# A change to a kernel

A Trainium2 kernel in raw Bass. Each change is traced through the code before it is run; then its result is given, and at the end why.

## The inputs

From the reference program:

~~~python
kernel_name = 'mk_dlrm_tower_d1_rec_r8_0fd68d'
~~~

The reference program's inputs, by name, type and shape:

~~~text
dense_ctx: float32 [512, 16]
ids: int32 [512, 32]
tbl_0: float32 [1000, 64]
tbl_1: float32 [1000, 64]
tbl_2: float32 [1000, 64]
tbl_3: float32 [12500, 64]
tbl_4: float32 [125000, 64]
tbl_5: float32 [12500, 64]
tbl_6: float32 [12500, 64]
tbl_7: float32 [1250, 64]
tbl_8: float32 [12500, 64]
tbl_9: float32 [12500, 64]
tbl_10: float32 [12500, 64]
tbl_11: float32 [12500, 64]
tbl_12: float32 [12500, 64]
tbl_13: float32 [12500, 64]
tbl_14: float32 [125000, 64]
tbl_15: float32 [1000, 64]
tbl_16: float32 [1000, 64]
tbl_17: float32 [12500, 64]
tbl_18: float32 [1250, 64]
tbl_19: float32 [12500, 64]
tbl_20: float32 [1250, 64]
tbl_21: float32 [12500, 64]
tbl_22: float32 [12500, 64]
tbl_23: float32 [1250, 64]
tbl_24: float32 [12500, 64]
tbl_25: float32 [1000, 64]
tbl_26: float32 [1000, 64]
tbl_27: float32 [1000, 64]
tbl_28: float32 [1000, 64]
tbl_29: float32 [1000, 64]
tbl_30: float32 [12500, 64]
tbl_31: float32 [12500, 64]
W_top1: float32 [512, 512]
b_top1: float32 [512]
W_top2: float32 [512, 256]
b_top2: float32 [256]
W_top3: float32 [256, 1]
L0_rec_kernel: float32 [64, 496, 64]
~~~

## The kernel

This version passes the check below. Lines that stand in the diff are not repeated here, as marked.

~~~python
import concourse.bass as bass
# ... lines 2 to 12 stand in the diff
RELU = mybir.ActivationFunctionType.Relu
P = 128
FEATURES, EMB, BATCH = 32, 64, 512
BTILES = BATCH // P
COUPLES = FEATURES // 2
# ... lines 18 to 94 stand in the diff
            return ctx.enter_context(nc.sbuf_tensor(name, shape, dt))
        def sem(name):
            return ctx.enter_context(nc.semaphore(name))
# ... lines 98 to 112 stand in the diff
        z_t = late[:, 0, :, :]
        dense_sb = late[:, 1, :, :]
        w1_sb = late[:, 2, :, :]
        b1_sb = sb("b1_sb", [P, H1T])
        w2_sb = sb("w2_sb", [P, H1T, H2])
        b2_sb = sb("b2_sb", [P, H2T])
# ... lines 119 to 134 stand in the diff
        weights_in = sem("weights_in")
        zeroed = sem("zeroed")
# ... lines 137 to 162 stand in the diff
        z_copied = sem("z_copied")
        h1_sum = sem("h1_sum")
        h1_ready = sem("h1_ready")
        h2_sum = sem("h2_sum")
        h2_ready = sem("h2_ready")
        y_sum = sem("y_sum")
        y_ready = sem("y_ready")
        y_out = sem("y_out")
        block = ctx.enter_context(nc.Block())
        @block.gpsimd
        def _(pool):
# ... lines 174 to 323 stand in the diff
                nc.scalar.activation(h1_t[:, n, :], bil[:, n // 2, n % 2, :], RELU,
                                     bias=b1_sb[:, n:n + 1]).then_inc(h1_ready, 1)
            for n in range(H2T):
                act.wait_ge(h2_sum, n + 1)
                nc.scalar.activation(h2_t[:, n, :], bil[:, 2, n, :], RELU,
                                     bias=b2_sb[:, n:n + 1]).then_inc(h2_ready, 1)
            act.wait_ge(y_sum, 1)
            nc.scalar.activation(y_sb[:, :], t_ps[:, 0:P], COPY).then_inc(y_ready, 1)
        @block.vector
        def _(dve):
            nc.vector.memset(ident[:, :], 0.0).then_inc(zeroed, 1)
            nc.vector.memset(pick[:, :], 0.0).then_inc(pick_zeroed, 1)
# ... lines 336 to 538 stand in the diff
            for n in range(H1T):
                nc.tensor.matmul(bil[:, n // 2, n % 2, :], w1_sb[:, BLOCKS - 1, n * P:(n + 1) * P],
                                 z_t[:, BLOCKS - 1, :], start=False, stop=True).then_inc(h1_sum, 1)
            for n in range(H1T):
                pe.wait_ge(h1_ready, n + 1)
                for m in range(H2T):
                    last = nc.tensor.matmul(bil[:, 2, m, :], w2_sb[:, n, m * P:(m + 1) * P], h1_t[:, n, :],
                                            start=(n == 0), stop=(n == H1T - 1))
                    if n == H1T - 1:
                        last.then_inc(h2_sum, 1)
            for m in range(H2T):
                pe.wait_ge(h2_ready, m + 1)
                for c in range(BTILES):
                    last = nc.tensor.matmul(
                        t_ps[c * STRIP:(c + 1) * STRIP, 0:P], w3_sb[:, m, :], h2_t[:, m, c * P:(c + 1) * P],
                        start=(m == 0), stop=(m == H2T - 1), tile_position=(0, c * STRIP))
            last.then_inc(y_sum, 1)
def kernel(**inputs):
    import numpy as np
    import concourse.bacc as bacc
# ... lines 559 to 595 stand in the diff
        "w1": w1_rows.transpose(1, 0, 2),
        "b1": np.asarray(inputs["b_top1"]).reshape(H1T, P).T,
        "w2": np.asarray(inputs["W_top2"]).reshape(H1T, P, H2).transpose(1, 0, 2),
        "b2": np.asarray(inputs["b_top2"]).reshape(H2T, P).T,
        "w3": w3,
    }
    nc = bacc.Bacc("TRN2", target_bir_lowering=False, num_devices=1)
    aps = {}
    for name in list(arrays):
        array = np.ascontiguousarray(arrays.pop(name))
        arrays[name + "_dram"] = array
        aps[name] = nc.dram_tensor(name + "_dram", array.shape, mybir.dt.from_np(array.dtype),
                                   kind="ExternalInput").ap()
    out = nc.dram_tensor("out_dram", (BATCH, 1), F32, kind="ExternalOutput").ap()
    build(nc, aps["ids"], aps["ids_hot"], [aps[f"tbl_{n}"] for n in ORDER], aps["kpairs"], aps["dense_rows"],
          aps["w1"], aps["b1"], aps["w2"], aps["b2"], aps["w3"], out.rearrange("(c b) o -> c (b o)", b=P))
    result = run_bass_kernel_spmd(nc, [arrays], core_ids=[0])
    return result.results[0]["out_dram"]
~~~

## The check

Each version is built for the chip and then run in the instruction-level simulator with its race detector on. The run must end, and the outputs must be finite and agree with the reference within bounds. A version can fail by a data race, a semaphore race, a deadlock, NaN or inf, wrong values, a read of memory that it has not written, or a refusal by the build. The simulator fills memory that was never written with NaN and refuses most reads of bytes that still belong to an earlier tile.

## Change 1, to the kernel above

~~~diff
--- before.py
+++ after.py
@@ -2,11 +2,9 @@
 from concourse import mybir
 from contextlib import ExitStack
 F32 = mybir.dt.float32
-F32R = mybir.dt.float32r
 I32 = mybir.dt.int32
 MULT = mybir.AluOpType.mult
 ADD = mybir.AluOpType.add
-SUB = mybir.AluOpType.subtract
 IS_EQUAL = mybir.AluOpType.is_equal
 NOT_EQUAL = mybir.AluOpType.not_equal
 COPY = mybir.ActivationFunctionType.Copy
@@ -18,77 +16,54 @@
 TABLE_ROWS = (1000, 1000, 1000, 12500, 125000, 12500, 12500, 1250, 12500, 12500, 12500, 12500, 12500, 12500,
               125000, 1000, 1000, 12500, 1250, 12500, 1250, 12500, 12500, 1250, 12500, 1000, 1000, 1000, 1000,
               1000, 12500, 12500)
-HOT_COUPLES = (0, 2)
-DUPLICATED = 4
-GATHERED = tuple(k for k in range(COUPLES) if k not in HOT_COUPLES)
-EARLY_FEATURES = [j for j in range(DUPLICATED) if j // 2 in GATHERED]
-ITEMS = [("feature", j) for j in EARLY_FEATURES] + [("couple", k) for k in GATHERED if 2 * k >= DUPLICATED]
-HOT = 2 * len(HOT_COUPLES)
+HOT = (0, 1, 3)
+GATHERED = tuple(c for c in range(COUPLES) if c not in HOT)
 HOT_ROWS = 1000
 HOT_CHUNKS = 8
 HOT_PARTS = HOT_ROWS // HOT_CHUNKS
-HOT_FEATURES = [n for n in range(FEATURES) if TABLE_ROWS[n] == HOT_ROWS][:HOT]
+HOT_SPRAYED = HOT_PARTS // 16 * 16
+HOT_FEATURES = [n for n in range(FEATURES) if TABLE_ROWS[n] == HOT_ROWS][:2 * len(HOT)]
 COLD_FEATURES = [n for n in range(FEATURES) if n not in HOT_FEATURES]
-ORDER = [HOT_FEATURES[2 * HOT_COUPLES.index(k) + h] if k in HOT_COUPLES else
-         COLD_FEATURES[2 * GATHERED.index(k) + h] for k in range(COUPLES) for h in range(2)]
-TILES = [(j, m) for j in range(1, FEATURES) for m in range((j + 1) // 2)]
-NTILES = len(TILES)
-ROUND = 4
-ROUNDS = NTILES // ROUND
-STEPS = NTILES // 2
-CHUNK = 16
-CHUNKS = NTILES // CHUNK
-CHUNK_ROUNDS = CHUNK // ROUND
-BLOCK_ROUNDS = P // (2 * ROUND)
-BLOCKS = ROUNDS // BLOCK_ROUNDS
+ORDER = [HOT_FEATURES[2 * HOT.index(c) + h] if c in HOT else COLD_FEATURES[2 * GATHERED.index(c) + h]
+         for c in range(COUPLES) for h in range(2)]
+STEPS = []
+for _c in range(COUPLES):
+    STEPS += [(_c, _m) for _m in range(_c)]
+    if _c % 2:
+        STEPS.append((_c, None))
+NSTEPS = len(STEPS)
+FIRST_STEP = [min((g for g, (c, m) in enumerate(STEPS) if c == k), default=0) for k in range(COUPLES)]
+CHUNK = 8
+CHUNKS = NSTEPS // CHUNK
+GROUP = 4
+GROUPS = NSTEPS // GROUP
+BLOCK_ROUNDS = 16
+BLOCKS = 4
+BLOCK_GROUPS = GROUPS // BLOCKS
 STRIP = 32
 PAIRS = FEATURES * (FEATURES - 1) // 2
 DENSE = 16
 H1, H2 = 512, 256
 H1T, H2T = H1 // P, H2 // P
-X_SLOTS = 4
-TABLE_SLOTS = 4
-M_SLOTS = 6
-HOT_SLOTS = 16
-K_SLOTS = 3
-PROD_SLOTS = 4
+X_SLOTS = 5
+PROD_SLOTS = 8
 BIL_SLOTS = 3
-FIRST_STEPS = 3
-AHEAD = 6
-POOL_FROM = 10
-WEIGHTS_AT = 5
-def first_tile(j):
-    return j // 2 * ((j + 1) // 2)
-def item_step(n):
-    kind, i = ITEMS[n]
-    j = i if kind == "feature" else 2 * i
-    last = i if kind == "feature" else 2 * i + 1
-    slot_free = -(-first_tile(max(0, last - M_SLOTS + 1)) // 2)
-    ahead = max(0, first_tile(j) - AHEAD) // 2
-    return max(slot_free, ahead, item_step(n - 1) + 1 if n else 0)
-def items_of(k):
-    return [n for n, (kind, i) in enumerate(ITEMS) if (i // 2 if kind == "feature" else i) == k]
-def copies_before(n):
-    return sum(kind == "couple" for kind, _ in ITEMS[:n])
-def position(f):
-    return 2 * HOT_COUPLES[f // 2] + f % 2
-def chunk_round(q):
-    return max(0, CHUNK_ROUNDS * q - 5)
-def high_round(q):
-    return max(q > 1, chunk_round(q) - 3)
-def z_row(tile, second):
-    r = tile // ROUND
-    return r // BLOCK_ROUNDS, STRIP * (tile % ROUND) + 2 * (r % BLOCK_ROUNDS) + second
+HOT_SLOTS = 8
+HOT_AT = CHUNKS - HOT_SLOTS
+WEIGHTS_AT = 10
+def arrival_step(c):
+    if c < 3:
+        return 0
+    if c == 3:
+        return 3
+    return FIRST_STEP[c] - (1 if c < 10 else 3)
+def z_row(g, t, h):
+    r = g // 2
+    return r // BLOCK_ROUNDS, STRIP * (2 * (g % 2) + t) + 2 * (r % BLOCK_ROUNDS) + h
 def build(nc, ids, ids_hot, tables, kpairs, dense_rows, w1, b1, w2, b2, w3, out):
-    items_at, chunks_at, high_at = {}, {}, {}
-    for n in range(len(ITEMS)):
-        items_at.setdefault(item_step(n), []).append(n)
-    for q in range(CHUNKS):
-        chunks_at.setdefault(chunk_round(q), []).append(q)
-        high_at.setdefault(high_round(q), []).append(q)
-    uses = [("hot", k) for k in HOT_COUPLES] + [("tiles", g) for g in range(STEPS)]
-    bil_slot = {use: n % BIL_SLOTS for n, use in enumerate(uses)}
-    before = {use: uses[n - BIL_SLOTS] for n, use in enumerate(uses) if n >= BIL_SLOTS}
+    arrivals_at = {}
+    for c in range(COUPLES):
+        arrivals_at.setdefault(arrival_step(c), []).append(c)
     ctx = ExitStack()
     with ctx:
         def sb(name, shape, dt=F32):
@@ -98,15 +73,9 @@
         ids_sb = sb("ids_sb", [P, BTILES, FEATURES], I32)
         x_rows = sb("x_rows", [P, X_SLOTS, BTILES, 2 * EMB])
         hot_row = sb("hot_row", [P, HOT_CHUNKS])
-        hot_table = sb("hot_table", [P, TABLE_SLOTS, HOT_CHUNKS, 2, EMB], F32R)
-        one_hot = sb("one_hot", [P, HOT_SLOTS - 4, BATCH], F32R)
         ident = sb("ident", [P, P])
         x_t = sb("x_t", [P, COUPLES, BATCH])
-        x_split = sb("x_split", [P, 2, 2, BATCH], F32R)
-        moving = sb("moving", [P, M_SLOTS, 2, BATCH], F32R)
-        k_raw = sb("k_raw", [P, 2, CHUNK // 2 * P])
-        k_split = sb("k_split", [P, 2, 2, CHUNK // 2 * P], F32R)
-        k_st = sb("k_st", [P, K_SLOTS, CHUNK, P], F32R)
+        k_sb = sb("k_sb", [P, CHUNKS, CHUNK * P])
         prod = sb("prod", [P, PROD_SLOTS, 2, BATCH])
         pick = sb("pick", [P, 2 * STRIP - 2])
         late = sb("late", [P, 3, BLOCKS, BATCH])
@@ -119,16 +88,13 @@
         w3_sb = sb("w3_sb", [P, H2T, STRIP])
         y_sb = sb("y_sb", [P, P])
         early = late[:, :, :, :].rearrange("p a b n -> p (a b) n")
-        hot_ids = early[:, 0:HOT, :].bitcast(I32)
-        hot_raw = early[:, HOT:2 * HOT, :].rearrange("p f (c e) -> p f c e", e=EMB)
-        one_hots = [one_hot[0:HOT_PARTS, i, :] for i in range(HOT_SLOTS - 4)] + [
-            x_split[0:HOT_PARTS, i // 2, i % 2, :] for i in range(4)]
+        hot_ids = early[:, 0:2 * len(HOT), :].bitcast(I32)
+        hot_table = early[:, 2 * len(HOT):4 * len(HOT), :].rearrange("p f (c e) -> p f c e", e=EMB)
+        one_hot = k_sb[:, HOT_AT:CHUNKS, :].rearrange("p s (f b) -> p s f b", f=2)
         h2_t = prod[:, 0, :, :]
         h1_t = prod[:, 1:3, :, :].rearrange("p a b n -> p (a b) n")
         bil = ctx.enter_context(nc.psum_tensor("bil", [P, BIL_SLOTS, 2, BATCH], F32))
         z_ps = ctx.enter_context(nc.psum_tensor("z_ps", [P, BATCH], F32))
-        def hot_bank(f):
-            return z_ps[:, :] if f == HOT - 1 else bil[:, bil_slot["hot", HOT_COUPLES[f // 2]], f % 2, :]
         t_ps = ctx.enter_context(nc.psum_tensor("t_ps", [P, BATCH], F32))
         ids_in = sem("ids_in")
         dense_in = [sem(f"dense_in{g}") for g in range(BLOCKS)]
@@ -137,26 +103,15 @@
         pick_zeroed = sem("pick_zeroed")
         ident_ready = sem("ident_ready")
         pick_ready = sem("pick_ready")
-        gathered = [[sem(f"gathered{i}_{h}") for h in range(2)] for i in range(X_SLOTS)]
+        gathered = [sem(f"gathered{i}") for i in range(X_SLOTS)]
         rows_numbered = sem("rows_numbered")
-        hot_ids_in = [sem(f"hot_ids_in{f}") for f in range(HOT)]
-        hot_raw_in = [sem(f"hot_raw_in{f}") for f in range(HOT)]
-        hot_high = sem("hot_high")
-        hot_low = sem("hot_low")
+        hot_ids_in = [sem(f"hot_ids_in{n}") for n in range(len(HOT))]
+        hot_table_in = [sem(f"hot_table_in{n}") for n in range(len(HOT))]
         hot_made = sem("hot_made")
         hot_used = sem("hot_used")
-        hot_added = sem("hot_added")
-        hot_ready = sem("hot_ready")
-        transposed = sem("transposed")
-        x_high = sem("x_high")
-        x_low = sem("x_low")
+        x_made = sem("x_made")
         x_ready = sem("x_ready")
-        x_copied = sem("x_copied")
-        k_in = [sem(f"k_in{i}") for i in range(2)]
-        k_high = sem("k_high")
-        k_low = sem("k_low")
-        k_low_late = sem("k_low_late")
-        k_placed = [sem(f"k_placed{i}") for i in range(K_SLOTS)]
+        k_in = [sem(f"k_in{q}") for q in range(CHUNKS)]
         bil_done = sem("bil_done")
         prod_done = sem("prod_done")
         summed = sem("summed")
@@ -174,150 +129,61 @@
             pool.wait_ge(zeroed, 1)
             nc.gpsimd.affine_select(out=ident[:, :], in_=ident[:, :], compare_op=NOT_EQUAL, fill=1.0,
                                     base=0, pattern=[[-1, P]], channel_multiplier=1).then_inc(ident_ready, 1)
-            nc.gpsimd.iota(hot_row[0:HOT_PARTS, :], pattern=[[1, HOT_CHUNKS]], base=0,
+            nc.gpsimd.iota(hot_row[:, :], pattern=[[1, HOT_CHUNKS]], base=0,
                            channel_multiplier=HOT_CHUNKS,
                            allow_small_or_imprecise_dtypes=True).then_inc(rows_numbered, 1)
             pool.wait_ge(ids_in, 16)
             for n, k in enumerate(GATHERED):
                 if n >= X_SLOTS:
-                    pool.wait_ge(transposed, items_of(GATHERED[n - X_SLOTS])[-1] + 1)
+                    pool.wait_ge(x_made, n - X_SLOTS + 1)
                 for half in range(2):
                     for c in range(BTILES):
                         nc.gpsimd.indirect_dma_start(
                             x_rows[:, n % X_SLOTS, c, half * EMB:(half + 1) * EMB], None, tables[2 * k + half],
                             bass.IndirectOffsetOnAxis(ap=ids_sb[:, c, 2 * k + half:2 * k + half + 1], axis=0),
-                        ).then_inc(gathered[n % X_SLOTS][half], 16)
-            for q in range(POOL_FROM, CHUNKS):
-                pool.wait_ge(k_high, q + 1)
-                nc.gpsimd.tensor_tensor(k_split[:, q % 2, 1, :], k_raw[:, q % 2, :],
-                                        k_split[:, q % 2, 0, :].bitcast(F32), SUB).then_inc(k_low_late, 1)
+                        ).then_inc(gathered[n % X_SLOTS], 16)
         @block.sync
         def _(sp):
             sp.dma_start(ids_sb[:, :, :], ids).then_inc(ids_in, 16)
-            def load_hot(f):
-                sp.dma_start(hot_ids[0:HOT_PARTS, f, :],
-                             ids_hot[f:f + 1, :].broadcast_to([HOT_PARTS, BATCH])).then_inc(hot_ids_in[f], 16)
-                sp.dma_start(hot_raw[0:HOT_PARTS, f, :, :],
-                             tables[position(f)].rearrange("(p c) e -> p c e", c=HOT_CHUNKS)).then_inc(hot_raw_in[f], 16)
-            for f in range(HOT):
-                load_hot(f)
-                if f == 1:
-                    sp.dma_start(k_raw[:, 0, :], kpairs[0, :, :]).then_inc(k_in[0], 16)
-            sp.dma_start(k_raw[:, 1, :], kpairs[1, :, :]).then_inc(k_in[1], 16)
-            half = CHUNK // 2
-            for q in range(CHUNKS):
-                if q == WEIGHTS_AT:
-                    sp.wait_ge(hot_low, HOT)
-                    sp.wait_ge(hot_made, HOT_CHUNKS * HOT)
-                if WEIGHTS_AT <= q < WEIGHTS_AT + BLOCKS:
-                    g = q - WEIGHTS_AT
+            def load_hot(n):
+                sp.dma_start(hot_ids[:, 2 * n:2 * n + 2, :],
+                             ids_hot[n:n + 1, :, :].broadcast_to([P, 2, BATCH])).then_inc(hot_ids_in[n], 16)
+                for h in range(2):
+                    rows = tables[2 * HOT[n] + h].rearrange("(p c) e -> p c e", c=HOT_CHUNKS)
+                    for first, last in ((0, HOT_SPRAYED), (HOT_SPRAYED, HOT_PARTS)):
+                        sp.dma_start(hot_table[first:last, 2 * n + h, :, :],
+                                     rows[first:last, :, :]).then_inc(hot_table_in[n], 16)
+            def load_k(q):
+                sp.dma_start(k_sb[:, q, :], kpairs[q, :, :]).then_inc(k_in[q], 16)
+            load_hot(0)
+            load_hot(1)
+            load_k(0)
+            load_hot(2)
+            for q in range(1, HOT_AT):
+                load_k(q)
+            sp.wait_ge(hot_used, HOT_CHUNKS * len(HOT))
+            for q in range(HOT_AT, CHUNKS):
+                load_k(q)
+                if q < HOT_AT + BLOCKS:
+                    g = q - HOT_AT
                     sp.dma_start(dense_sb[:, g, :], dense_rows[:, g, :]).then_inc(dense_in[g], 16)
-                elif WEIGHTS_AT + BLOCKS <= q < WEIGHTS_AT + 2 * BLOCKS:
-                    g = q - WEIGHTS_AT - BLOCKS
+                else:
+                    g = q - HOT_AT - BLOCKS
                     sp.dma_start(w1_sb[:, g, :], w1[:, g, :]).then_inc(weights_in, 16)
                     sp.dma_start(w2_sb[:, g, :], w2[:, g, :]).then_inc(weights_in, 16)
-                elif q == WEIGHTS_AT + 2 * BLOCKS:
-                    for dst, src in ((b1_sb[:, :], b1), (b2_sb[:, :], b2), (w3_sb[:, :, :], w3)):
-                        sp.dma_start(dst, src).then_inc(weights_in, 16)
-                sp.wait_ge(k_high, q + 1)
-                if q < POOL_FROM:
-                    sp.wait_ge(k_low, q + 1)
-                else:
-                    sp.wait_ge(k_low_late, q - POOL_FROM + 1)
-                if q + 2 < CHUNKS:
-                    sp.dma_start(k_raw[:, q % 2, :], kpairs[q + 2, :, :]).then_inc(k_in[q % 2], 16)
-                if q >= K_SLOTS:
-                    sp.wait_ge(bil_done, (q - K_SLOTS + 1) * CHUNK // 2)
-                for tiles in range(2):
-                    for part in range(2):
-                        sp.dma_start(
-                            k_st[part * EMB:(part + 1) * EMB, q % K_SLOTS,
-                                 tiles * half:(tiles + 1) * half, :].bitcast(F32),
-                            k_split[tiles * EMB:(tiles + 1) * EMB, q % 2, part, :].bitcast(F32).rearrange(
-                                "p (t n) -> p t n", t=half),
-                        ).then_inc(k_placed[q % K_SLOTS], 16)
+            for dst, src in ((b1_sb[:, :], b1), (b2_sb[:, :], b2), (w3_sb[:, :, :], w3)):
+                sp.dma_start(dst, src).then_inc(weights_in, 16)
             sp.wait_ge(y_ready, 1)
             sp.dma_start(out, y_sb[0:P:STRIP, :]).then_inc(y_out, 16)
             sp.wait_ge(y_out, 16)
         @block.scalar
         def _(act):
-            def split_k(q):
-                act.wait_ge(k_in[q % 2], 16 * (q // 2 + 1))
-                if q >= 2:
-                    act.wait_ge(k_placed[(q - 2) % K_SLOTS], 64 * ((q - 2) // K_SLOTS + 1))
-                nc.scalar.activation(k_split[:, q % 2, 0, :], k_raw[:, q % 2, :], COPY).then_inc(k_high, 1)
-            def split_table(f):
-                act.wait_ge(hot_raw_in[f], 16)
-                if f >= TABLE_SLOTS:
-                    act.wait_ge(hot_used, HOT_CHUNKS * (f - TABLE_SLOTS + 1))
-                nc.scalar.activation(hot_table[0:HOT_PARTS, f % TABLE_SLOTS, :, 0, :], hot_raw[0:HOT_PARTS, f, :, :],
-                                     COPY).then_inc(hot_high, 1)
-            def wait_for_slot(j):
-                last = j - M_SLOTS
-                if last >= 0 and first_tile(last + 1) > 0:
-                    act.wait_ge(bil_done, (first_tile(last + 1) - 1) // 2 + 1)
-                if last >= 0 and last // 2 in HOT_COUPLES:
-                    act.wait_ge(hot_added, 2 * HOT_COUPLES.index(last // 2) + last % 2 + 1)
-            def prepare_hot(f):
-                j = position(f)
-                act.wait_ge(hot_used, HOT_CHUNKS * (f + 1))
-                wait_for_slot(j)
-                for part in range(2):
-                    for copy in range(2):
-                        last = nc.scalar.activation(
-                            moving[copy * EMB:(copy + 1) * EMB, j % M_SLOTS, part, :],
-                            hot_bank(f)[part * EMB:(part + 1) * EMB, :], COPY)
-                last.then_inc(hot_ready, 1)
-            def prepare_feature(n):
-                j = ITEMS[n][1]
-                rows = slice(j % 2 * EMB, (j % 2 + 1) * EMB)
-                act.wait_ge(transposed, n + 1)
-                wait_for_slot(j)
-                nc.scalar.activation(moving[:, j % M_SLOTS, 0, :], t_ps[:, :], COPY).then_inc(x_high, 1)
-                act.wait_ge(x_low, n + 1)
-                nc.scalar.activation(x_t[rows, j // 2, :], t_ps[rows, :], COPY).then_inc(x_ready, 1)
-            def prepare_couple(n):
-                k = ITEMS[n][1]
-                act.wait_ge(transposed, n + 1)
-                s = n % 2
-                if n >= 2 and ITEMS[n - 2][0] == "couple":
-                    act.wait_ge(x_copied, 2 * copies_before(n - 2) + 2)
-                nc.scalar.activation(x_split[:, s, 0, :], t_ps[:, :], COPY).then_inc(x_high, 1)
-                for feature in range(2):
-                    wait_for_slot(2 * k + feature)
-                    rows = slice(feature * EMB, (feature + 1) * EMB)
-                    for part in range(2):
-                        if part == 0:
-                            act.wait_ge(x_high, n + 1)
-                        else:
-                            act.wait_ge(x_low, n + 1)
-                        for copy in range(2):
-                            last = nc.scalar.activation(
-                                moving[copy * EMB:(copy + 1) * EMB, (2 * k + feature) % M_SLOTS, part, :],
-                                x_split[rows, s, part, :].bitcast(F32), COPY)
-                    last.then_inc(x_copied, 1)
-                    if feature == 0:
-                        nc.scalar.activation(x_t[:, k, :], t_ps[:, :], COPY).then_inc(x_ready, 1)
-            split_table(0)
-            split_table(1)
-            split_k(0)
-            split_table(2)
-            split_table(3)
-            prepare_hot(0)
-            split_k(1)
-            prepare_hot(1)
-            prepare_feature(0)
-            prepare_feature(1)
-            prepare_hot(2)
-            prepare_hot(3)
-            prepare_couple(2)
-            split_k(2)
-            for g in range(FIRST_STEPS, STEPS):
-                if g % 2 == 0:
-                    for q in high_at.get(g // 2, []):
-                        split_k(q)
-                for n in items_at.get(g, []):
-                    prepare_couple(n)
+            for c in range(COUPLES):
+                if c in HOT:
+                    act.wait_ge(hot_used, HOT_CHUNKS * (HOT.index(c) + 1))
+                else:
+                    act.wait_ge(x_made, GATHERED.index(c) + 1)
+                nc.scalar.activation(x_t[:, c, :], t_ps[:, :], COPY).then_inc(x_ready, 1)
             act.wait_ge(weights_in, 16 * (2 * BLOCKS + 3))
             for n in range(H1T):
                 act.wait_ge(h1_sum, n + 1)
@@ -336,203 +202,114 @@
             dve.wait_ge(pick_zeroed, 1)
             nc.vector.memset(pick[0:EMB, STRIP - 2:STRIP - 1], 1.0)
             nc.vector.memset(pick[EMB:P, STRIP - 1:STRIP], 1.0).then_inc(pick_ready, 1)
-            def split_k(q):
-                dve.wait_ge(k_high, q + 1)
-                nc.vector.tensor_tensor(k_split[:, q % 2, 1, :], k_raw[:, q % 2, :],
-                                        k_split[:, q % 2, 0, :].bitcast(F32), SUB).then_inc(k_low, 1)
-            def split_table(f):
-                dve.wait_ge(hot_high, f + 1)
-                nc.vector.tensor_tensor(hot_table[0:HOT_PARTS, f % TABLE_SLOTS, :, 1, :],
-                                        hot_raw[0:HOT_PARTS, f, :, :],
-                                        hot_table[0:HOT_PARTS, f % TABLE_SLOTS, :, 0, :].bitcast(F32),
-                                        SUB).then_inc(hot_low, 1)
-            def match(f, first, last):
-                dve.wait_ge(hot_ids_in[f], 16)
-                for c in range(first, last):
-                    made = f * HOT_CHUNKS + c
+            def match(n):
+                dve.wait_ge(hot_ids_in[n], 16)
+                for c in range(HOT_CHUNKS):
+                    made = n * HOT_CHUNKS + c
                     if made >= HOT_SLOTS:
                         dve.wait_ge(hot_used, made - HOT_SLOTS + 1)
-                    nc.vector.tensor_scalar(one_hots[made % HOT_SLOTS], hot_ids[0:HOT_PARTS, f, :],
+                    nc.vector.tensor_scalar(one_hot[0:HOT_PARTS, made % HOT_SLOTS, :, :],
+                                            hot_ids[0:HOT_PARTS, 2 * n:2 * n + 2, :],
                                             hot_row[0:HOT_PARTS, c:c + 1], None, IS_EQUAL).then_inc(hot_made, 1)
-            def add_hot(f):
-                j = position(f)
-                rows = slice(j % 2 * EMB, (j % 2 + 1) * EMB)
-                dve.wait_ge(hot_ready, f + 1)
-                nc.vector.tensor_tensor(x_t[rows, j // 2, :], moving[EMB:P, j % M_SLOTS, 0, :].bitcast(F32),
-                                        moving[EMB:P, j % M_SLOTS, 1, :].bitcast(F32), ADD).then_inc(hot_added, 1)
-            def split_x(n):
-                kind, i = ITEMS[n]
-                dve.wait_ge(x_high, n + 1)
-                parts = moving[:, i % M_SLOTS, :, :] if kind == "feature" else x_split[:, n % 2, :, :]
-                nc.vector.tensor_tensor(parts[:, 1, :], t_ps[:, :], parts[:, 0, :].bitcast(F32),
-                                        SUB).then_inc(x_low, 1)
-            starts = {first_tile(2 * m + 2) - 1 for m in range(COUPLES)}
             def multiply(g):
+                c, m = STEPS[g]
                 dve.wait_ge(bil_done, g + 1)
                 if g >= PROD_SLOTS:
-                    dve.wait_ge(summed, (g - PROD_SLOTS) // 2 + 1)
-                for tile in (2 * g, 2 * g + 1):
-                    m = TILES[tile][1]
-                    if tile in starts:
-                        if m in GATHERED:
-                            dve.wait_ge(x_ready, items_of(m)[-1] + 1)
-                        else:
-                            dve.wait_ge(hot_added, 2 * HOT_COUPLES.index(m) + 2)
-                slot = bil_slot["tiles", g]
-                ma, mb = TILES[2 * g][1], TILES[2 * g + 1][1]
-                if mb == ma + 1:
-                    nc.vector.tensor_tensor(prod[:, g % PROD_SLOTS, :, :], bil[:, slot, :, :],
-                                            x_t[:, ma:ma + 2, :], MULT).then_inc(prod_done, 1)
-                else:
-                    nc.vector.tensor_tensor(prod[:, g % PROD_SLOTS, 0, :], bil[:, slot, 0, :],
-                                            x_t[:, ma, :], MULT)
-                    nc.vector.tensor_tensor(prod[:, g % PROD_SLOTS, 1, :], bil[:, slot, 1, :],
-                                            x_t[:, mb, :], MULT).then_inc(prod_done, 1)
+                    dve.wait_ge(summed, (g - PROD_SLOTS) // GROUP + 1)
+                if m is None:
+                    x = x_t[:, c - 1:c + 1, :]
+                else:
+                    x = x_t[:, m:m + 1, :].broadcast_to([P, 2, BATCH])
+                nc.vector.tensor_tensor(prod[:, g % PROD_SLOTS, :, :], bil[:, g % BIL_SLOTS, :, :],
+                                        x, MULT).then_inc(prod_done, 1)
             def finish_block(g):
-                dve.wait_ge(summed, BLOCK_ROUNDS * (g + 1))
+                dve.wait_ge(summed, BLOCK_GROUPS * (g + 1))
                 dve.wait_ge(dense_in[g], 16)
                 nc.vector.tensor_tensor(z_t[:, g, :], z_ps[:, :], dense_sb[:, g, :], ADD).then_inc(z_copied, 1)
             dve.wait_ge(rows_numbered, 1)
-            match(0, 0, 2)
-            split_table(0)
-            match(0, 2, HOT_CHUNKS)
-            split_k(0)
-            split_table(1)
-            match(1, 0, HOT_CHUNKS)
-            add_hot(0)
-            split_table(2)
-            match(2, 0, HOT_CHUNKS // 2)
-            add_hot(1)
-            split_x(0)
-            match(2, HOT_CHUNKS // 2, HOT_CHUNKS)
-            split_x(1)
-            split_table(3)
-            match(3, 0, HOT_CHUNKS // 2)
-            match(3, HOT_CHUNKS // 2, HOT_CHUNKS)
-            multiply(0)
-            split_k(1)
-            multiply(1)
-            add_hot(2)
-            add_hot(3)
-            split_x(2)
-            multiply(2)
-            for g in range(FIRST_STEPS, STEPS):
-                if g % 2 == 0:
-                    for q in chunks_at.get(g // 2, []):
-                        if 1 < q < POOL_FROM:
-                            split_k(q)
-                if g % (2 * BLOCK_ROUNDS) == 2:
-                    finish_block(g // (2 * BLOCK_ROUNDS) - 1)
+            for n in range(len(HOT)):
+                match(n)
+            for g in range(NSTEPS):
+                if g % (GROUP * BLOCK_GROUPS) == 2 * GROUP and g > 2 * GROUP:
+                    finish_block(g // (GROUP * BLOCK_GROUPS) - 1)
                 multiply(g)
-                for n in items_at.get(g, []):
-                    split_x(n)
             finish_block(BLOCKS - 1)
         @block.tensor
         def _(pe):
-            def wait_for_banks(*use):
-                kind, n = before.get(use, (None, None))
-                if kind == "tiles":
-                    pe.wait_ge(prod_done, n + 1)
-                if kind == "hot":
-                    pe.wait_ge(hot_ready, min(HOT - 1, 2 * HOT_COUPLES.index(n) + 2))
-            def look_up(f, first=0, last=HOT_CHUNKS):
-                if first == 0:
-                    pe.wait_ge(hot_low, f + 1)
-                    if f % 2 == 0:
-                        wait_for_banks("hot", HOT_COUPLES[f // 2])
-                for c in range(first, last):
-                    made = f * HOT_CHUNKS + c
+            def look_up(c):
+                n = HOT.index(c)
+                pe.wait_ge(hot_table_in[n], 64)
+                if c >= 1:
+                    pe.wait_ge(x_ready, c)
+                for q in range(HOT_CHUNKS):
+                    made = n * HOT_CHUNKS + q
                     pe.wait_ge(hot_made, made + 1)
-                    nc.tensor.matmul(
-                        hot_bank(f),
-                        hot_table[0:HOT_PARTS, f % TABLE_SLOTS, c, :, :].rearrange("p a e -> p (a e)"),
-                        one_hots[made % HOT_SLOTS], start=(c == 0), stop=(c == HOT_CHUNKS - 1),
-                    ).then_inc(hot_used, 1)
-            def transpose(n):
-                kind, i = ITEMS[n]
-                k = i // 2 if kind == "feature" else i
-                slot = GATHERED.index(k) % X_SLOTS
-                for half in [i % 2] if kind == "feature" else [0, 1]:
-                    pe.wait_ge(gathered[slot][half], 16 * BTILES * (GATHERED.index(k) // X_SLOTS + 1))
-                if n >= 1:
-                    pe.wait_ge(x_ready, n)
-                for c in range(BTILES):
-                    if kind == "feature":
-                        for copy in range(2):
-                            last = nc.tensor.matmul(
-                                t_ps[copy * EMB:(copy + 1) * EMB, c * P:(c + 1) * P],
-                                x_rows[:, slot, c, i % 2 * EMB:(i % 2 + 1) * EMB], ident[:, :],
-                                tile_position=(0, copy * EMB))
-                    else:
-                        last = nc.tensor.transpose(t_ps[:, c * P:(c + 1) * P], x_rows[:, slot, c, :], ident[:, :])
-                last.then_inc(transposed, 1)
+                    for h in range(2):
+                        last = nc.tensor.matmul(
+                            t_ps[h * EMB:(h + 1) * EMB, :], hot_table[0:HOT_PARTS, 2 * n + h, q, :],
+                            one_hot[0:HOT_PARTS, made % HOT_SLOTS, h, :],
+                            start=(q == 0), stop=(q == HOT_CHUNKS - 1), tile_position=(0, h * EMB))
+                    last.then_inc(hot_used, 1)
+            def transpose(c):
+                n = GATHERED.index(c)
+                pe.wait_ge(gathered[n % X_SLOTS], 16 * 2 * BTILES * (n // X_SLOTS + 1))
+                if c >= 1:
+                    pe.wait_ge(x_ready, c)
+                for b in range(BTILES):
+                    last = nc.tensor.transpose(t_ps[:, b * P:(b + 1) * P], x_rows[:, n % X_SLOTS, b, :], ident[:, :])
+                last.then_inc(x_made, 1)
+            def arrive(c):
+                if c in HOT:
+                    look_up(c)
+                else:
+                    transpose(c)
             def contract(g):
-                slot = bil_slot["tiles", g]
-                wait_for_banks("tiles", g)
+                c, m = STEPS[g]
+                if g % CHUNK == 0:
+                    pe.wait_ge(k_in[g // CHUNK], 16)
+                if g == FIRST_STEP[c]:
+                    pe.wait_ge(x_ready, c + 1)
+                if g >= BIL_SLOTS:
+                    pe.wait_ge(prod_done, g - BIL_SLOTS + 1)
                 for t in range(2):
-                    tile = 2 * g + t
-                    j = TILES[tile][0]
-                    for part in range(2):
+                    rows = slice(t * EMB, (t + 1) * EMB)
+                    moving = c - 1 if m is None and t == 0 else c
+                    last = nc.tensor.matmul(
+                        bil[:, g % BIL_SLOTS, t, :], k_sb[rows, g // CHUNK, g % CHUNK * P:(g % CHUNK + 1) * P],
+                        x_t[rows, moving, :], start=True, stop=True, tile_position=(t * EMB, 0))
+                last.then_inc(bil_done, 1)
+            def sum_group(b):
+                pe.wait_ge(prod_done, GROUP * (b + 1))
+                if b % BLOCK_GROUPS == 0 and b > 0:
+                    pe.wait_ge(z_copied, b // BLOCK_GROUPS)
+                for g in range(GROUP * b, GROUP * (b + 1)):
+                    s = g // 2 % BLOCK_ROUNDS
+                    for t in range(2):
+                        strip = 2 * (g % 2) + t
                         last = nc.tensor.matmul(
-                            bil[:, slot, t, :], k_st[:, tile // CHUNK % K_SLOTS, tile % CHUNK, :],
-                            moving[:, j % M_SLOTS, part, :], start=(part == 0), stop=(part == 1))
-                last.then_inc(bil_done, 1)
-            def step(g):
-                if g % (CHUNK // 2) == 0:
-                    q = g // (CHUNK // 2)
-                    pe.wait_ge(k_placed[q % K_SLOTS], 64 * (q // K_SLOTS + 1))
-                for j in sorted({TILES[2 * g][0], TILES[2 * g + 1][0]}):
-                    if first_tile(j) >= 2 * g:
-                        if j // 2 in HOT_COUPLES:
-                            pe.wait_ge(hot_ready, 2 * HOT_COUPLES.index(j // 2) + j % 2 + 1)
-                        elif j < DUPLICATED:
-                            pe.wait_ge(x_low, ITEMS.index(("feature", j)) + 1)
-                        else:
-                            pe.wait_ge(x_copied, 2 * copies_before(ITEMS.index(("couple", j // 2))) + j % 2 + 1)
-                contract(g)
-            def sum_round(r):
-                g, s = r // BLOCK_ROUNDS, r % BLOCK_ROUNDS
-                pe.wait_ge(prod_done, 2 * r + 2)
-                if r == 0:
-                    pe.wait_ge(hot_ready, HOT)
-                if s == 0 and g >= 1:
-                    pe.wait_ge(z_copied, g)
-                for c in range(ROUND):
-                    last = nc.tensor.matmul(
-                        z_ps[c * STRIP:(c + 1) * STRIP, :],
-                        pick[:, STRIP - 2 - 2 * s:2 * STRIP - 2 - 2 * s],
-                        prod[:, (2 * r + c // 2) % PROD_SLOTS, c % 2, :],
-                        start=(s == 0), stop=(s == BLOCK_ROUNDS - 1), tile_position=(0, c * STRIP))
+                            z_ps[strip * STRIP:(strip + 1) * STRIP, :],
+                            pick[:, STRIP - 2 - 2 * s:2 * STRIP - 2 - 2 * s],
+                            prod[:, g % PROD_SLOTS, t, :],
+                            start=(s == 0), stop=(s == BLOCK_ROUNDS - 1), tile_position=(0, strip * STRIP))
                 last.then_inc(summed, 1)
             pe.wait_ge(ident_ready, 1)
             pe.wait_ge(pick_ready, 1)
-            look_up(0)
-            look_up(1)
-            transpose(0)
-            look_up(2, 0, HOT_CHUNKS // 2)
-            transpose(1)
-            look_up(2, HOT_CHUNKS // 2, HOT_CHUNKS)
-            step(0)
-            step(1)
-            look_up(3)
-            step(2)
-            transpose(2)
-            for g in range(FIRST_STEPS, STEPS):
-                for n in items_at.get(g, []):
-                    transpose(n)
-                step(g)
-                if g % 2 == 1:
-                    sum_round(g // 2 - 1)
+            for g in range(NSTEPS):
+                for c in arrivals_at.get(g, []):
+                    arrive(c)
+                contract(g)
+                if g % GROUP == GROUP - 1 and g >= GROUP:
+                    sum_group(g // GROUP - 1)
             def sum_ready_blocks(n):
                 for g in range(BLOCKS - 1):
                     nc.tensor.matmul(bil[:, n // 2, n % 2, :], w1_sb[:, g, n * P:(n + 1) * P], z_t[:, g, :],
                                      start=(g == 0), stop=False)
             pe.wait_ge(weights_in, 16 * (2 * BLOCKS + 3))
             pe.wait_ge(z_copied, BLOCKS - 1)
-            pe.wait_ge(prod_done, STEPS - 2)
+            pe.wait_ge(prod_done, NSTEPS - 1)
             sum_ready_blocks(2)
             sum_ready_blocks(3)
-            sum_round(ROUNDS - 1)
+            sum_group(GROUPS - 1)
             sum_ready_blocks(0)
             sum_ready_blocks(1)
             pe.wait_ge(z_copied, BLOCKS)
@@ -559,37 +336,46 @@
     from concourse.bass_utils import run_bass_kernel_spmd
     first, second = np.triu_indices(FEATURES, k=1)
     number = {(int(i), int(j)): n for n, (i, j) in enumerate(zip(first, second))}
-    def pair(tile, h):
-        j, m = TILES[tile]
-        if 2 * m + h == j:
-            return PAIRS, False
-        a, b = ORDER[2 * m + h], ORDER[j]
-        return number[min(a, b), max(a, b)], b < a
+    def pair(g, t, h):
+        c, m = STEPS[g]
+        if m is not None:
+            return ORDER[2 * c + t], ORDER[2 * m + h]
+        if h == t:
+            return None
+        return ORDER[2 * (c - 1 + t) + t], ORDER[2 * (c - 1 + t) + h]
     weight = np.asarray(inputs["L0_rec_kernel"])
     both = np.concatenate([weight.transpose(1, 0, 2), weight.transpose(1, 2, 0),
                            np.zeros((1, EMB, EMB), weight.dtype)])
-    pairs = [pair(t, h) for t in range(NTILES) for h in range(2)]
-    padded = both[[2 * PAIRS if n == PAIRS else n + PAIRS * turned for n, turned in pairs]].transpose(1, 0, 2)
-    kpairs = padded.reshape(EMB, CHUNKS, 2, CHUNK // 2 * P).transpose(1, 2, 0, 3).reshape(
-        CHUNKS, P, CHUNK // 2 * P)
+    chosen = np.full((NSTEPS, 2, 2), 2 * PAIRS)
+    row_of = np.full((BLOCKS, P), PAIRS)
+    dense_of = np.full((BLOCKS, P), DENSE)
+    empty = 0
+    for g in range(NSTEPS):
+        for t in range(2):
+            for h in range(2):
+                at = z_row(g, t, h)
+                features = pair(g, t, h)
+                if features is None:
+                    row_of[at], dense_of[at] = PAIRS + empty, empty
+                    empty += 1
+                else:
+                    b, a = features
+                    n = number[min(a, b), max(a, b)]
+                    chosen[g, t, h] = n + PAIRS * (b < a)
+                    row_of[at] = n
+    kpairs = both[chosen].transpose(0, 1, 3, 2, 4).reshape(CHUNKS, CHUNK, P, P).transpose(0, 2, 1, 3).reshape(
+        CHUNKS, P, CHUNK * P)
     w1 = np.asarray(inputs["W_top1"])
-    row_of = np.full((BLOCKS, P), PAIRS)
-    for t in range(NTILES):
-        for h in range(2):
-            row_of[z_row(t, h)] = pair(t, h)[0]
-    dense_of = np.full((BLOCKS, P), DENSE)
-    paddings = [z_row(t, 1) for t, (j, m) in enumerate(TILES) if 2 * m + 1 == j]
-    for d, at in enumerate(paddings):
-        row_of[at], dense_of[at] = PAIRS + d, d
     w1_rows = w1[row_of]
     dense = np.asarray(inputs["dense_ctx"]).T
     dense_rows = np.concatenate([dense, np.zeros((1, BATCH), dense.dtype)], axis=0)[dense_of]
     w3 = np.zeros((P, H2T, STRIP), w1.dtype)
     w3[:, :, 0] = np.asarray(inputs["W_top3"]).reshape(H2T, P).T
     ids = np.asarray(inputs["ids"])[:, ORDER]
+    hot_columns = [2 * c + h for c in HOT for h in range(2)]
     arrays = {
         "ids": ids.reshape(BTILES, P, FEATURES).transpose(1, 0, 2),
-        "ids_hot": ids[:, [position(f) for f in range(HOT)]].T,
+        "ids_hot": ids[:, hot_columns].T.reshape(len(HOT), 2, BATCH),
         **{f"tbl_{n}": np.asarray(inputs[f"tbl_{n}"]) for n in range(FEATURES)},
         "kpairs": kpairs,
         "dense_rows": dense_rows.transpose(1, 0, 2),
~~~

### Trace

1. Hunks in order.
- Constants: F32R and SUB go. HOT = (0, 1, 3), with new STEPS, FIRST_STEP, CHUNK = 8, GROUP = 4, PROD_SLOTS 8, X_SLOTS 5, and new `arrival_step` and `z_row`.
- Buffers: the split, moving and k_st tensors are replaced by `k_sb`. `hot_table` aliases `late`, and `one_hot` aliases `k_sb[:, 8:16]`. `hot_bank` goes.
- Semaphores: `gathered` has one per slot, `k_in` one per chunk, and `hot_table_in` and `x_made` are new. The split and copy semaphores go.
- Pool and sync: the residual subtraction goes. Hot rows and k chunks load directly.
- Scalar: one copy per couple, `t_ps` to `x_t`.
- Vector: `match`, `multiply` and `finish_block` are rewritten.
- Tensor: look_up into `t_ps`, row-tiled `contract`, `sum_group`, and a changed tail wait.
- Host: kpairs, row_of, dense_of and ids_hot are rebuilt.

2. Counts. Couple c gives c steps, plus one if c is odd: 120 + 8, so NSTEPS = 128, CHUNKS = 16, GROUPS = 32, BLOCK_GROUPS = 8. FIRST_STEP for couples 1 to 6 is 0, 2, 4, 8, 12, 18, and for couple 15 it is 112. Arrivals never go backwards (0, 0, 0, 3, 7, 11, 17, ..., 109), which matches the scalar queue's order. SBUF grows nowhere near a limit: k_sb 64 KiB, x_t 32, prod 32, late 24, x_rows 10, the rest small. PSUM is six `bil` banks plus z_ps and t_ps, eight in all.

3. Are hot bytes written before use, and are the aliases safe? `early` has 12 rows: 0–5 hold ids and 6–11 hold tables. The tables arrive as 2 halves × 2 DMAs × 16 = 64, and `pe.wait_ge(hot_table_in[n], 64)` is the full total. The ranges 0:112 and 112:125 cover HOT_PARTS. Row number p*8+c in `hot_row` matches `"(p c) e -> p c e"`. `dense_sb` (rows 4–7), `w1_sb` (rows 8–11) and k chunks 8–15 all load behind `sp.wait_ge(hot_used, HOT_CHUNKS * len(HOT))`, which is 24. The 24th look-up pair waited for `hot_made` 24, so the matches have also finished reading ids and writing one_hot. These aliases are closed.

4. Does match deadlock against look_up? Made 16 to 23 need hot_used 9 to 16, and look_up(0) and look_up(1) supply 16 at g = 0. The multiplies follow all matches on the vector queue. The tensor queue waits for prod_done only from g = 3, after look_up(3), which needs hot_made 24 and x_ready 3. Everything needed is available.

5. t_ps. look_up puts its two groups at partitions 0–63 and 64–127, which are separate quadrants, so each start clears only its own bits. PSUM rules in the Trainium skill make a zero region the bank by the quadrants written. Reuse waits `x_ready, c`, and the scalar queue writes x_t after hot_used 8(n+1) or x_made. Couples 0, 1, 2, 3, 4 need hot_used 8, 16, then x_made 1, hot_used 24, x_made 2, which matches issue. x_rows reuse waits x_made n-4, and the tensor engine waits 128(n//5+1).

6. contract. Tiles t = 0 and t = 1 are different row tiles, but they write banks 2s and 2s+1, so the skill's rule against two row tiles sharing a bank holds. For g = 3 the slot is 0 and prod_done ≥ 1 frees it. For g = 64 the slot is 1 and prod_done ≥ 62 means step 61 is done. For g = 127 the slot is 127 % 3 = 1 and prod_done ≥ 125 means step 124 is done. Before the tail, slot reuse is ordered.

7. multiply has no x_ready wait of its own. It waits bil_done g+1, and the tensor engine waited `x_ready, c + 1` at FIRST_STEP[c], so the x_t copy comes before it. Each instruction has one PSUM input and one SBUF input. prod slot reuse: g = 8 waits summed 1, g = 64 waits 15, g = 127 waits 30.

8. z. Group b is summed at g = 4b+7. At g = 39 sum_group(8) waits z_copied 1; finish_block(0) precedes multiply(40) and needs summed 8, which was made at g = 35. multiply(39) depends on contract(39), already issued. There is no cycle, and blocks 1 and 2 follow at 72 and 104. Row 32*strip + 2s + h agrees with the pick slice.

9. Host. `both[chosen]` transposed to (g, t, k, h, out) gives partition t*64+k and column h*64+out, matching k_sb's reading. In a None step, t = 0 uses couple c-1 and t = 1 uses couple c, as `pair` does; the h == t entries are zero matrices and receive the 16 dense rows. The turned flag is still b < a with b the moving feature. Values agree so far.

10. Tail. After contract(127), sum_group(30) waits prod_done 124. Then the tensor queue waits weights_in 176 (11 × 16, correct), z_copied 3, and `pe.wait_ge(prod_done, NSTEPS - 1)`, which is 127. That value means multiply(126) is finished. Next, `sum_ready_blocks(2)` and `sum_ready_blocks(3)` write `bil[:, n // 2, n % 2, :]`, that is slot 1, both banks, with start=True. Which steps may still hold slot 1? Step 125 used slot 2, step 126 slot 0, and step 127 slot 1. So multiply(127), which raises prod_done to 128, is still entitled to read slot 1.

11. Does another wait close it? z_copied 3 comes from finish_block(2), before multiply(104). weights_in concerns only loads. `sum_group(GROUPS - 1)` waits prod_done 128, but it stands after both calls. In the old code the two hot uses shifted the rotation: step 127 sat in slot (127+2) % 3 = 0, step 126 in 2 and step 125 in 1, so STEPS - 2 = 126 covered slot 1. The new rotation `g % BIL_SLOTS` lost that shift, and the wait covers the wrong slot.

12. Consequence. multiply(127) reads both banks of slot 1 while tensor matmuls overwrite them, with nothing between. The skill's PSUM page says a tensor write and a vector read on one bank and quadrant collide, with wrong data. The vector engine starts multiply(127) once 126 is finished, at the same moment the tensor wait opens, so the overlap is real as well as unordered.

13. Weighing: the earlier aliases, slots, deadlock paths and host layout close. The one fault is the unordered write of bil slot 1 against multiply(127)'s read, present on every schedule. Wrong values could follow, but the race detector should meet the access pair first. The forecast is a data race.

Verdict before the run: it fails with a data race (chance of passing: 4 in 100).

### Result

The version failed with a data race.

~~~text
PsumBankConflict: PSUM bank conflict (core 0): PE WRITE(bil) and the earlier DVE READ(bil) both use PSUM bank 2, partitions 0-31, and nothing orders them: the earlier instruction is DVE instruction #159 and engine PE is only synchronized with DVE instructions through #158.
Prior Instruction I-915 : DVE TensorTensor wait:S[summed]>=30 out=[dt.float32@prod_set+7168:[[8192, 128], [1, 1024]]] in=[dt.float32@bil_set+1024:[[3072, 128], [1, 1024]], dt.float32@x_t_set+7168:[[8192, 128], [1, 1024]]] op=AluOpType.mult  update:S[prod_done]++1
Current Instruction I-1775 :  PE Matmult wait:S[prod_done]>=127 out=[dt.float32@bil_set+1024:[[3072, 128], [1, 512]]] in=[dt.float32@late_set:[[6144, 128], [1, 512]], dt.float32@late_set+4352:[[6144, 128], [1, 128]]] start_tensor_calc=True stop_tensor_calc=False tile_size=(128, 128) tile_position=(0, 0) 
~~~

## Trying a fix

Steps 10 and 11 found this: PE I-1775 writes `bil` bank 2, slot 1, after `prod_done` 127, while DVE I-915, multiply(127), still reads it. Slot 0 is free at 127, so a repair can fill it first and slot 1 after `sum_group(GROUPS - 1)` waits for 128.

~~~diff
--- before.py
+++ after.py
@@ -308,9 +308,9 @@
             pe.wait_ge(z_copied, BLOCKS - 1)
             pe.wait_ge(prod_done, NSTEPS - 1)
+            sum_ready_blocks(0)
+            sum_ready_blocks(1)
+            sum_group(GROUPS - 1)
             sum_ready_blocks(2)
             sum_ready_blocks(3)
-            sum_group(GROUPS - 1)
-            sum_ready_blocks(0)
-            sum_ready_blocks(1)
             pe.wait_ge(z_copied, BLOCKS)
             for n in range(H1T):
~~~

`prod_done` 127 frees slot 0, last read by multiply(126), and `sum_group(GROUPS - 1)` waits for 128 before slot 1 is overwritten. Slot 2 was freed at 126. No count or space total changes, and all four partial sums still precede the closing matmuls. `h1_t` and `h2_t` overlay `prod` slots whose sums come earlier on the tensor queue. The remaining risk is a wrong value or a fault in the rewritten parts that the race hid. Chance of passing: 90 in 100.

The patched version passed the check.

The run confirms that the reordered tail ends without a race and with values in bounds; the patched version was not run on a chip. The patch cures the fault and keeps both the new slot rotation and the overlap, since slot 0 is filled while `multiply(127)` may still run. Waiting for `NSTEPS` before the old order would also order the pair, at the price of that overlap.

## Why change 1 failed

The deciding rule is that a tensor write and a vector read on one PSUM bank and quadrant need ordering. It is in the Trainium skill's PSUM page. By that page, overlap on a chip raises `PSUM_COLLISION` and returns mostly wrong data; not run there. Before the change, step 125 was the last to hold slot 1, and `STEPS - 2` = 126 on `prod_done` covered it.

The trace in hindsight. The forecast was right. Step 10 decided it, and step 11 excluded the other waits and found the lost shift. Recounts agree: 120 + 8 = 128 steps, weights_in 11 × 16 = 176, summed 30 at g = 127, prod_done 124 for `sum_group(30)`. Step 12's overlap in time is an inference about the schedule; the message proves only that the pair is unordered. The patched version's passing run shows no checker objection to the aliases, look-up chain and host layout closed in steps 3 to 9. No second fault was named.

To carry over. When a change alters which PSUM slot each loop step uses, recompute which step last reads every slot reused after the loop, and check that the semaphore count waited for before each reuse includes that step.
